# A change to a kernel

A Trainium2 kernel in raw Bass. Each change is traced through the code before it is run; then its result is given, and at the end why.

## The kernel

This version passes the check below. Parts that the changes do not touch are left out, as marked.

~~~python
from contextlib import ExitStack
import numpy as np
import concourse.bass as bass
from concourse import mybir
F32 = mybir.dt.float32
I32 = mybir.dt.int32
BF16 = mybir.dt.bfloat16
ALU = mybir.AluOpType
ACT = mybir.ActivationFunctionType
AX = mybir.AxisListType
P = 128
B, T, D = 8, 512, 256
TB = T // P
DH = D // P
# ... lines 15 to 18 left out
H2 = 16
W2 = D // H2
DI = 512
JB = DI // P
# ... lines 23 to 27 left out
MASKED = 1000000.0
VEC_LAYOUT = {}
# ... lines 30 to 50 left out
        self.eng, self.sem, self.per, self.base, self.n = eng, sem, per, b * per, 0
# ... lines 52 to 69 left out
def setup_block(nc, io, keep):
    with ExitStack() as ctx:
        sb = lambda name, shape: ctx.enter_context(nc.sbuf_tensor(name, shape, F32))
        sems = Semaphores(nc, ctx)
        sem = lambda name: sems(name)
# ... lines 75 to 81 left out
        ps = ctx.enter_context(nc.psum_tensor("su_ps", [P, 4, 2 * DH * B], F32))
        ps_gate = ctx.enter_context(nc.psum_tensor("su_ps_gate", [P, 2, D], F32))
        vecs, rows, ident, ones, eps, coef = (keep[k] for k in ("vecs", "rows", "ident", "ones", "eps", "coef"))
# ... lines 85 to 87 left out
        with nc.Block("setup") as block:
# ... lines 89 to 111 left out
            def _(pe):
# ... lines 113 to 115 left out
                for l, name in enumerate(STYLE):
                    for part in range(2 * DH):
                        first = part if name in ("L0", "L2") else (part + DH) % (2 * DH)
# ... lines 119 to 131 left out
            def _(dve):
# ... lines 133 to 135 left out
                for l, name in enumerate(STYLE):
                    two = "2" if name in ("L0", "L2") else ""
                    bias = vecs[:, VEC_LAYOUT[name + "_scale_b"][0]:VEC_LAYOUT[name + "_scale_b"][0] + DH]
# ... lines 139 to 156 left out
def linear_attention(nc, io, keep):
    with ExitStack() as ctx:
        sb = lambda name, shape: ctx.enter_context(nc.sbuf_tensor("l0_" + name, shape, F32))
        sems = Semaphores(nc, ctx)
        sem = lambda name: sems("l0_" + name)
        pb = lambda name: ctx.enter_context(nc.psum_tensor("l0_" + name, [P, 2, T], F32))
        vecs, rows, ident, ones, eps, coef = (keep[k] for k in ("vecs", "rows", "ident", "ones", "eps", "coef"))
# ... lines 164 to 167 left out
        mask_add = sb("mask_add", [1, 2, T])
# ... lines 169 to 172 left out
        stats, moments, rstd = sb("stats", [P, TB, 6]), sb("moments", [P, TB, 2]), sb("rstd", [P, TB])
        stats2, moments2, rstd2 = sb("stats2", [P, TB, 6]), sb("moments2", [P, TB, 2]), sb("rstd2", [P, TB])
# ... lines 175 to 187 left out
        moments_ok, rstd_ok, xn_ok, xn_tr, xnT_ok, madd_ok = (
            sem("moments"), sem("rstd"), sem("xn"), sem("xn_tr"), sem("xnT"), sem("madd"))
        q_mm, k_mm, v_mm, q_sub, q_exp, q_ok, kmax_ok, kexp_ok, k_tr, ktok_ok, v_ok, rks_ok = (
            sem("q_mm"), sem("k_mm"), sem("v_mm"), sem("q_sub"), sem("q_exp"), sem("q_ok"), sem("kmax"), sem("kexp"),
            sem("k_tr"), sem("ktok"), sem("v_ok"), sem("rks"))
        att_mm, att_ok, q_tr, qT_ok, y_mm, m2_ok, rstd2_ok, yn_ok, yn_tr, hT_ok, o_mm, res_ok, a_steps, v_steps = (
            sem("att_mm"), sem("att_ok"), sem("q_tr"), sem("qT_ok"), sem("y_mm"), sem("m2"), sem("rstd2"), sem("yn"),
            sem("yn_tr"), sem("hT"), sem("o_mm"), sem("res"), sem("a_steps"), sem("v_steps"))
# ... lines 196 to 199 left out
        with nc.Block("layer0") as block:
# ... lines 201 to 289 left out
            def _(act):
                act.sem_inc(hT_ok, 1)
                act.wait_ge(w_in, 32)
                with act.Fori(0, B // 2) as pair:
                    for p in range(2):
# ... lines 295 to 300 left out
                        for h in range(DH):
                            last = act.activation(xnT[:, h, :], ps_t[:, h, :], ACT.Identity, scale=vec(vecs, "L0_ln_w")[:, h:h + 1],
                                                  bias=vec(vecs, "L0_ln_b")[:, h:h + 1])
# ... lines 304 to 323 left out
                        for h in range(DH):
                            last = act.activation(hT[:, h, :], ps_t[:, h, :], ACT.Silu, scale=coef[:, 0, 0, h, bass.ds(b, 1)],
                                                  bias=coef[:, 0, 1, h, bass.ds(b, 1)])
# ... lines 327 to 329 left out
            def _(pe):
                pe.wait_ge(w_in, 32)
                with pe.Fori(0, B // 2) as pair:
                    for p in range(2):
# ... lines 334 to 346 left out
                        def project(dst, src, weight, bias):
                            for t in range(TB):
                                for k in range(DH):
                                    pe.matmul(dst[:, t, :], src[:, k, t * P:(t + 1) * P], weight[:, k, :], start=(k == 0), stop=False)
                                last = pe.matmul(dst[:, t, :], ones[0:1, 0:P], bias, start=False, stop=True)
                            return last
# ... lines 353 to 402 left out
def mamba(nc, io, keep, layer, src, dst, gathered):
# ... lines 404 to 406 left out
    with ExitStack() as ctx:
        sb = lambda name, shape, dt=F32: ctx.enter_context(nc.sbuf_tensor(pre + name, shape, dt))
        sems = Semaphores(nc, ctx)
        sem = lambda name: sems(pre + name)
        vecs, ident, eps, coef = (keep[k] for k in ("vecs", "ident", "eps", "coef"))
# ... lines 412 to 415 left out
        stats, moments, rstd = sb("stats", [P, TB, 6]), sb("moments", [P, TB, 2]), sb("rstd", [P, TB])
# ... lines 417 to 441 left out
        ps_y = ctx.enter_context(nc.psum_tensor(pre + "ps_y", [P, JB, T], F32))
        ps_dbu = ctx.enter_context(nc.psum_tensor(pre + "ps_dbu", [P, DBU_RING, T], F32))
        misc = ctx.enter_context(nc.psum_tensor(pre + "misc", [P, T], F32))
        w_ld, a_exp_ok, pad_ok, x_ld, idx_ld, idx_ok = sem("w_ld"), sem("a_exp"), sem("pad"), sem("x_ld"), sem("idx_ld"), sem("idx_ok")
        mom_ok, rstd_ok, xn_ok, xn_tr, mod_ok = sem("mom"), sem("rstd"), sem("xn"), sem("xn_tr"), sem("mod")
# ... lines 447 to 453 left out
        y_ok, yg_ok, out_mm, og_ok, res_ld, res_ok, stored, y_st, yr_ld = (
# ... lines 455 to 459 left out
        def first(b):
            return isinstance(b, int) and b == 0
        def early(b):
            return isinstance(b, int) and b < 2
# ... lines 464 to 470 left out
        with nc.Block(f"layer{layer}") as block:
# ... lines 472 to 535 left out
            def _(act):
                act.activation(a_neg[:], vec(vecs, L + "_A_log"), ACT.Exp).then_inc(a_exp_ok, 1)
                act.wait_ge(a_ok, 1)
                def ln_rstd(b):
                    chain = Chain(act, prep_a, 2, b)
                    act.wait_ge(mom_ok, b + 1)
                    chain.link(act.activation(rstd[:], moments[:, :, 1], ACT.Ln, bias=eps[:]))
                    act.activation(rstd[:], rstd[:], ACT.Exp, scale=-0.5).then_inc(rstd_ok, 1)
                    return chain
                def mod(b, half):
                    act.wait_ge(xn_tr, b * DH + half + 1)
                    act.activation(modT[:, half, :], misc[:], ACT.Identity, scale=coef[:, li, 0, half, bass.ds(b, 1)],
                                   bias=coef[:, li, 1, half, bass.ds(b, 1)]).then_inc(mod_ok, 1)
# ... lines 549 to 609 left out
            def _(dve):
# ... lines 611 to 616 left out
                def ln_stats(b):
                    dve.wait_ge(x_ld, (b + 1) * 16 * x_loads)
                    for t in range(TB):
                        last = dve.bn_stats(stats[:, t, :], x_in[:, t, :])
                    last.then_inc(prep_v, 1)
                    dve.wait_ge(prep_v, b * PREP_V + 1)
                    dve.sem_inc(passed_v, 1)
                    for t in range(TB):
                        last = dve.bn_aggr(moments[:, t, :], stats[:, t, :])
                    last.then_inc(mom_ok, 1)
                def ln_apply(b):
                    dve.wait_ge(rstd_ok, b + 1)
                    for t in range(TB):
                        last = dve.tensor_scalar(x_in[:, t, :], x_in[:, t, :], moments[:, t, 0:1], rstd[:, t:t + 1], ALU.subtract, ALU.mult)
                    last.then_inc(xn_ok, 1)
# ... lines 632 to 696 left out
            def _(pool):
                pool.sem_inc(hc_ok, CREDIT)
                pool.sem_inc(res_ok, CREDIT)
                if gathered:
                    pool.wait_ge(idx_ld, 32)
                def gather_x(b):
                    if not first(b):
                        pool.wait_ge(xn_tr, b * DH)
                        pool.sem_inc(passed_p, 1)
                        pool.tensor_scalar(idx_x[:], idx_x[:], float(T), None, ALU.add).then_inc(idx_ok, 1)
                        pool.wait_ge(idx_ok, b)
                        pool.sem_inc(passed_p, 1)
                    for t in range(TB):
                        pool.indirect_dma_start(x_in[:, t, :], None, src[:, :], bass.IndirectOffsetOnAxis(ap=idx_x[:, t:t + 1], axis=0)).then_inc(x_ld, 16)
                def silu_gate(b, p):
                    pool.wait_ge(u_ok, b * 2 + 2)
                    for j in range(JB):
                        pool.wait_ge(y_ok, b * JB + j + 1)
                        pool.tensor_tensor(y[:, j, :], y[:, j, :], z[:, p, j, :], ALU.mult).then_inc(yg_ok, 1)
                def residual(b, tp):
# ... lines 717 to 719 left out
                    pool.tensor_tensor(res[:, 2 * tp:2 * tp + 2, :], res[:, 2 * tp:2 * tp + 2, :], og[:, tp, :, :], ALU.add).then_inc(res_ok, 1)
                def gather_y(b, p):
                    pool.wait_ge(y_st, b * OUT_PARTS * 16 + OUT_PARTS * 16 + 16)
                    pool.wait_ge(res_ok, b + CREDIT)
                    pool.sem_inc(passed_p, 1)
                    for t in range(TB):
                        pool.indirect_dma_start(y_rows[:, t, :], None, y_dram[p], bass.IndirectOffsetOnAxis(ap=idx[:, t:t + 1], axis=0)).then_inc(yr_ld, 16)
                def residual_rows(b):
                    pool.wait_ge(yr_ld, (b + 1) * 16 * TB)
                    pool.wait_ge(res_ld, b * 16 + 16)
                    pool.tensor_tensor(res[:], res[:], y_rows[:], ALU.add).then_inc(res_ok, 1)
                def body(b, p, has_post, has_prep):
                    for s in range(UNITS):
# ... lines 733 to 744 left out
                        pool.tensor_tensor(hc[:, s % HC_RING, :], h[:, s % H_RING, :], c_all[:, (n // C_GROUP) % 2, n % C_GROUP, :], ALU.mult).then_inc(hc_ok, 1)
# ... lines 746 to 756 left out
            def _(pe):
                pe.wait_ge(w_ld, 16 * 5)
                pe.sem_inc(dbu_ok, CREDIT)
                pe.sem_inc(sum_ok, CREDIT)
                pe.sem_inc(out_mm, 1)
                def xn_half(b, half, after_post):
                    pe.wait_ge(xn_ok, b + 1)
                    if half:
                        pe.wait_ge(mod_ok, b * DH + 1)
                    elif after_post:
                        pe.wait_ge(og_ok, b * OUT_PARTS - OUT_PARTS)
                    elif not first(b):
                        pe.wait_ge(duT_ok, b * TB)
                    for t in range(TB):
                        last = pe.transpose(misc[:, t * P:(t + 1) * P], x_in[:, t, half * P:(half + 1) * P], ident[:])
                    last.then_inc(xn_tr, 1)
# ... lines 773 to 793 left out
                def dt_proj(b, p, j):
# ... lines 795 to 798 left out
                    pe.matmul(misc[:], w_dt[:, j * P:(j + 1) * P], x_dbl[0:R, p, :], start=True, stop=True).then_inc(dt_mm, 1)
# ... lines 800 to 828 left out
                def add_unit(b, s, has_post):
                    n, j = s // JB, s % JB
                    if n == 0 and has_post:
                        pe.wait_ge(y_ok, b * JB - JB + j + 1)
                    pe.wait_ge(hc_ok, b * UNITS + s + 1 + CREDIT)
                    pe.matmul(ps_y[:, j, :], ident[:], hc[:, s % HC_RING, :], start=(n == 0), stop=(n == N - 1), skip_group_check=True).then_inc(sum_ok, 1)
                LAG = 3
                def body(b, p, has_post, has_prep):
                    for s in range(UNITS):
# ... lines 838 to 841 left out
                        for t in range(TB):
                            last = pe.transpose(ps_dbu[:, dbu_slot(s), t * P:(t + 1) * P], dub[:, n % 2, t, j * P:(j + 1) * P], ident[:])
                        last.then_inc(dbu_ok, 1)
                        if s >= LAG:
                            add_unit(b, s - LAG, has_post)
                        if has_post and s in (6, 10):
                            out_proj(b - 1, (s - 6) // 4)
                        if has_prep:
                            prep_step(s, b + 1, 1 - p, has_post)
                    for s in range(UNITS - LAG, UNITS):
                        add_unit(b, s, has_post)
                for s in range(UNITS):
                    prep_step(s, 0, 0, False)
                batches(pe, body)
                for tp in range(OUT_PARTS):
                    out_proj(B - 1, tp)
        sems.clear(f"layer{layer}_clear")
# ... lines 859 to 864 stand in the diff
MASK_AT = len(Q_PARTS) * W2
MAX_AT = MASK_AT + 3
STACK = MAX_AT + 3
HALF_USES = PAIRS * TB // 2
def softmax_attention(nc, io, keep):
    with ExitStack() as ctx:
        sb = lambda name, shape, dt=F32: ctx.enter_context(nc.sbuf_tensor("l2_" + name, shape, dt))
        sems = Semaphores(nc, ctx)
        sem = lambda name: sems("l2_" + name)
        vecs, rows, ident, ones, eps, coef = (keep[k] for k in ("vecs", "rows", "ident", "ones", "eps", "coef"))
# ... lines 875 to 896 stand in the diff
        ps_y = ctx.enter_context(nc.psum_tensor("l2_ps_y", [P, T], F32))
        misc = ctx.enter_context(nc.psum_tensor("l2_misc", [P, T], F32))
        w_ld, fill_ok, mask_ok, mask_p1, mask_p2, mask_p3, mask_st = (
            sem("w_ld"), sem("fill"), sem("mask"), sem("mask_p1"), sem("mask_p2"), sem("mask_p3"), sem("mask_st"))
        x_ld, mom_ok, rstd_ok, xn_ok, xn_tr, xnT_ok = sem("x_ld"), sem("mom"), sem("rstd"), sem("xn"), sem("xn_tr"), sem("xnT")
# ... lines 902 to 910 stand in the diff
        st_ok, ln_a, ln_b, passed = sem("st"), sem("ln_a"), sem("ln_b"), sem("passed")
        OUT = TB // 2
        def row(name):
            r = ROWS.index(name)
# ... lines 915 to 921 stand in the diff
            return isinstance(b, int) and b < 2
        def batches(body):
            def one(eng):
                body(0, 0, False, True, True)
                with eng.Fori(0, 2) as two:
# ... lines 927 to 929 left out
                body(B - 2, (B - 2) % 2, True, True, False)
                body(B - 1, (B - 1) % 2, True, False, False)
            return one
        with nc.Block("layer2") as block:
            @block.sync
# ... lines 935 to 941 stand in the diff
                        sp.wait_ge(xn_tr, b * DH)
                    sp.dma_start(x_in[:], rows_of(io["x2"], b)).then_inc(x_ld, 16)
                def parts_out(b, p):
                    sp.wait_ge(p3_ok, b * 2 * DH + 2 * DH)
                    for i in range(2):
                        for a in range(3):
                            sp.dma_start(io["parts"][p, i, a, :, :].rearrange("(g p) t -> p g t", p=P), parts[:, i, a, :, :]).then_inc(parts_st, 16)
                def stack(b, p):
                    sp.wait_ge(parts_st, b * 96 + 96)
                    if not early(b):
                        sp.wait_ge(exp_ok, (b - 1) * PAIRS * TB + RING)
                    for i, (dst, order) in enumerate(((qs, Q_PARTS), (ks, K_PARTS))):
                        for s, a in enumerate(order):
                            sp.dma_start(dst[s * W2:(s + 1) * W2, p, :, :], io["parts"][p, i, a, :, :].rearrange("(h c) t -> c h t", c=W2)).then_inc(stack_ld, 16)
                    sp.dma_start(ks[MASK_AT:MASK_AT + 3, p, :, :], io["mask_parts"][bass.ds(b, 1), :, :].rearrange("b a t -> a b t").to_broadcast([3, H2, T])).then_inc(stack_ld, 16)
                def max_out(b, p, g):
                    sp.wait_ge(m3_ok, b * GROUPS + g + 1)
                    for a in range(3):
                        sp.dma_start(qs[MAX_AT + a:MAX_AT + a + 1, p, g * GH:(g + 1) * GH, :].rearrange("o h (t n) -> o (h t) n", n=P),
                                     m_parts[:, g, a, :]).then_inc(m_ld[g], 16)
# ... lines 962 to 964 left out
                def out(b):
                    sp.wait_ge(res_ok, b * OUT + OUT)
# ... lines 967 to 985 left out
                sp.wait_ge(mask_p3, 1)
                sp.dma_start(io["mask_parts"], mask_parts[:]).then_inc(mask_st, 16)
                sp.wait_ge(mask_st, 16)
                parts_out(0, 0)
                sp.wait_ge(fill_ok, 4)
# ... lines 991 to 997 left out
                sp.wait_ge(stored, 16 * B + 16)
            @block.gpsimd
            def _(pool):
                pool.memset(qs[MASK_AT:STACK, :, :, :], 1.0).then_inc(fill_ok, 1)
                pool.wait_ge(fill_ok, 1)
# ... lines 1003 to 1024 stand in the diff
                        last = dve.bn_stats(stats[:, t, :], x_in[:, t, :])
                    last.then_inc(st_ok, 1)
                    dve.wait_ge(st_ok, b + 1)
                    dve.sem_inc(passed, 1)
                    for t in range(TB):
                        last = dve.bn_aggr(moments[:, t, :], stats[:, t, :])
                    last.then_inc(mom_ok, 1)
                def ln_apply(b):
                    dve.wait_ge(rstd_ok, b + 1)
                    for t in range(TB):
                        last = dve.tensor_scalar(x_in[:, t, :], x_in[:, t, :], moments[:, t, 0:1], rstd[:, t:t + 1], ALU.subtract, ALU.mult)
                    last.then_inc(xn_ok, 1)
                def split(b, i, g):
# ... lines 1038 to 1048 stand in the diff
                    if not first(b):
                        dve.wait_ge(m_ld[g], b * 48)
# ... lines 1051 to 1061 stand in the diff
                    if u % (2 * TB) == 0 and not first(b):
# ... lines 1063 to 1084 stand in the diff
                    for t in range(TB):
                        last = dve.bn_aggr(moments2[:, t, :], stats2[:, t, :])
                    last.then_inc(mom2_ok, 1)
# ... lines 1088 to 1094 stand in the diff
                    dve.wait_ge(res_ld, b * 16 + 16)
                    dve.tensor_tensor(res[:, 2 * t:2 * t + 2, :], misc[:].rearrange("p (k d) -> p k d", d=D), res[:, 2 * t:2 * t + 2, :], ALU.add).then_inc(res_ok, 1)
                @batches
                def run(b, p, has_post, has_next, has_after):
                    n = 0
                    for i in range(2 * HALF_USES):
                        n += 1
                        if i < HALF_USES:
                            maximum(b, HALF_USES + i, n % RING)
                            n += 1
# ... lines 1105 to 1125 stand in the diff
                    ln_apply(b)
                    for i in range(2):
                        for g in range(DH):
                            split(b, i, g)
                stage_a(0)
                for u in range(HALF_USES):
                    maximum(0, u, u % RING)
                    if u == 10:
# ... lines 1134 to 1140 stand in the diff
                    result(B - 1, t)
            @block.scalar
            def _(act):
                act.wait_ge(w_ld, 48)
                act.wait_ge(fill_ok, 4)
                act.sem_inc(exp_ok, RING)
                def ln_rstd(b, mom, mom_sem, out, step, ok):
                    act.wait_ge(mom_sem, b + 1)
                    act.activation(out[:], mom[:, :, 1], ACT.Ln, bias=eps[:]).then_inc(step, 1)
                    act.wait_ge(step, b + 1)
                    act.activation(out[:], out[:], ACT.Exp, scale=-0.5).then_inc(ok, 1)
                def xnT_half(b, h):
                    act.wait_ge(xn_tr, b * DH + h + 1)
                    act.activation(xnT[:, h, :], misc[:], ACT.Identity, scale=vec(vecs, "L2_ln_w")[:, h:h + 1],
                                   bias=vec(vecs, "L2_ln_b")[:, h:h + 1]).then_inc(xnT_ok, 1)
                def first_part(b, i, g):
                    act.wait_ge(qk_mm, b * 2 * DH + i * DH + g + 1)
                    if i == 0 and g == 0 and not first(b):
                        act.wait_ge(parts_st, b * 96)
                    act.activation(parts[:, i, 0, g, :], misc[:], ACT.Identity, bias=vec(vecs, "L2_q_bias" if i == 0 else "L2_k_bias")[:, g:g + 1]).then_inc(p1_ok, 1)
# ... lines 1161 to 1167 stand in the diff
                    last.then_inc(v_ok, 1)
                def silu_half(b, h):
                    act.wait_ge(yn_tr, b * DH + h + 1)
                    act.activation(hT[:, h, :], misc[:], ACT.Silu, scale=coef[:, 2, 0, h, bass.ds(b, 1)],
                                   bias=coef[:, 2, 1, h, bass.ds(b, 1)]).then_inc(hT_ok, 1)
                @batches
                def run(b, p, has_post, has_next, has_after):
                    n = 0
# ... lines 1176 to 1195 stand in the diff
                        xnT_half(b, h)
                    for i in range(2):
                        for g in range(DH):
                            first_part(b, i, g)
                stage_a(0)
                for h in range(OUT):
                    v_part(0, 0, h)
                stage_a(1)
                run(act)
                ln_rstd(B - 1, moments2, mom2_ok, rstd2, ln_b, rstd2_ok)
                for h in range(DH):
                    silu_half(B - 1, h)
            @block.tensor
            def _(pe):
                pe.wait_ge(w_ld, 48)
                pe.wait_ge(fill_ok, 4)
                reader = [None]
                def take(ok, value):
                    if reader[0]:
                        pe.wait_ge(*reader[0])
                    reader[0] = (ok, value)
                def xn_half(b, h):
                    pe.wait_ge(xn_ok, b + 1)
                    take(xnT_ok, b * DH + h + 1)
                    for t in range(TB):
                        last = pe.transpose(misc[:, t * P:(t + 1) * P], x_in[:, t, h * P:(h + 1) * P], ident[:])
                    last.then_inc(xn_tr, 1)
                def project(b, i, g):
                    pe.wait_ge(xnT_ok, b * DH + DH)
                    take(rest_ok, b * 2 * DH + i * DH + g + 1)
                    weight = wq if i == 0 else wk
                    for k in range(DH):
                        last = pe.matmul(misc[:], weight[:, k, g * P:(g + 1) * P], xnT[:, k, :], start=(k == 0), stop=(k == DH - 1))
                    last.then_inc(qk_mm, 1)
                def tokens(src, weight, bias, h):
                    for t in (2 * h, 2 * h + 1):
                        o = misc[:, (t % 2) * D:(t % 2 + 1) * D]
                        for k in range(DH):
                            pe.matmul(o, src[:, k, t * P:(t + 1) * P], weight[:, k, :], start=(k == 0), stop=False)
                        last = pe.matmul(o, ones[0:1, 0:P], row(bias), start=False, stop=True)
                    return last
                def v_rows(b, h):
                    take(v_ok, b * OUT + h + 1)
                    tokens(xnT, wv, "L2_bv", h).then_inc(v_mm, 1)
                def max_rows(b, g):
                    pe.wait_ge(smax_ok, b * PAIRS * TB + (g + 1) * 2 * TB + RING)
                    take(mr_ok, b * GROUPS + g + 1)
                    pe.transpose(misc[0:GH * TB, 0:P], q_max[:, g, :, :].rearrange("p h t -> p (h t)"), ident[:]).then_inc(m_tr, 1)
                def yn_half(b, p, h):
# ... lines 1245 to 1266 stand in the diff
                        pe.wait_ge(stack_ld, (b + 1) * 16 * 13)
                    for i in range(2):
                        hd = 2 * pair + i
                        last = pe.matmul(ring[:, slot, i, :], qs[0:MAX_AT, p, hd, t * P:(t + 1) * P], ks[0:MAX_AT, p, hd, :], start=True, stop=True)
                    last.then_inc(s_mm, 1)
                def exp_scores(b, p, u, slot):
                    pair, t = u // TB, u % TB
                    if u % (2 * TB) == 0:
                        pe.wait_ge(m_ld[pair // 2], b * 48 + 48)
                    for i in range(2):
                        hd = 2 * pair + i
                        last = pe.matmul(ring[:, slot, i, :], ks[:, p, hd, t * P:(t + 1) * P], qs[:, p, hd, :], start=True, stop=True)
                    last.then_inc(exp_mm, 1)
                @batches
                def run(b, p, has_post, has_next, has_after):
                    U = PAIRS * TB
                    uses = []
                    def slot_free(n):
                        if n >= RING:
                            pe.wait_ge(*uses[n - RING])
# ... lines 1287 to 1294 stand in the diff
                        uses.append((exp_ok, b * U + i + 1 + RING))
                        if i < HALF_USES or has_next:
                            bb, u = (b, HALF_USES + i) if i < HALF_USES else (b + 1, i - HALF_USES)
# ... lines 1298 to 1319 stand in the diff
                        xn_half(b, h)
                    for i in range(2):
                        for g in range(DH):
                            project(b, i, g)
                stage_a(0)
                for h in range(OUT):
                    v_rows(0, h)
                for u in range(HALF_USES):
                    if u >= RING:
                        pe.wait_ge(smax_ok, u + 1)
                    max_scores(0, 0, u, u % RING)
                    if u == 9:
# ... lines 1332 to 1338 stand in the diff
                    project_out(B - 1, h)
        sems.clear("layer2_clear")
def build(nc, io):
    with ExitStack() as ctx:
        sb = lambda name, shape: ctx.enter_context(nc.sbuf_tensor(name, shape, F32))
        keep = {
            "vecs": sb("vecs", [P, NVEC]),
            "rows": sb("rows", [1, len(ROWS) * D]),
            "ident": sb("ident", [P, P]),
# ... lines 1348 to 1350 left out
            "x1_stored": [ctx.enter_context(nc.semaphore(f"x1_stored_{p}")) for p in ("even", "odd")],
# ... lines 1352 to 1411 left out
def kernel(**inputs):
# ... lines 1413 to 1415 left out
    arrays, io = {}, {}
    for name, a in _layout(inputs).items():
        arrays[f"in_{name}"] = a
        io[name] = nc.dram_tensor(f"in_{name}", a.shape, mybir.dt.from_np(a.dtype), kind="ExternalInput").ap()
    io["out"] = nc.dram_tensor("out_0_dram", (B * T, D), F32, kind="ExternalOutput").ap()
    for name in ("x1", "x2", "x3"):
        io[name] = nc.dram_tensor(name + "_dram", (B * T, D), F32).ap()
    for name in ("y_even", "y_odd"):
        io[name] = nc.dram_tensor(name + "_dram", (T, D), F32).ap()
    io["parts"] = nc.dram_tensor("parts_dram", (2, 2, 3, D, T), BF16).ap()
    io["mask_parts"] = nc.dram_tensor("mask_parts_dram", (B, 3, T), BF16).ap()
    io["gates"] = nc.dram_tensor("gates_dram", (2, B, D), F32).ap()
    io["c_rows"] = nc.dram_tensor("c_rows_dram", (2, N, T), F32).ap()
# ... lines 1429 to 1431 left out
~~~

## The check

Each version is built for the chip and then run in the instruction-level simulator with its race detector on. The run must end, and the outputs must be finite and agree with the reference within bounds. A version can fail by a data race, a semaphore race, a deadlock, NaN or inf, wrong values, a read of memory that it has not written, or a refusal by the build. The simulator fills memory that was never written with NaN and refuses most reads of bytes that still belong to an earlier tile. The race detector takes semaphore waits and drains, with what follows from them, as order. Queue order serves between TensorE's matmuls and transposes, except in the row-tile case below; on another engine it does not order a compute instruction's write after an earlier compute instruction's read, whatever the distance. It also counts as data races, when nothing orders them, two engines on one PSUM bank and 32-partition quadrant, reads included; two matmuls from different row tiles of one tiling mode into one bank and quadrant; and two Pool instructions in which different Q7 cores both read or both write the same 16 partitions, the cores being counted from each operand's start partition. A wait on an engine's compute instruction covers its earlier compute instructions. Most reads of SBUF or PSUM bytes last written under another tensor's name are refused, padding included.

## Change 1, to the kernel above

~~~diff
--- before.py
+++ after.py
@@ -859,6 +859,8 @@
 PAIRS = H2 // 2
 GROUPS = 4
 GH = H2 // GROUPS
+GU = 2 * TB
+V_COLS = P // GH
 RING = 3
 Q_PARTS = (0, 0, 1, 1, 0, 2)
 K_PARTS = (0, 1, 0, 1, 2, 0)
@@ -875,22 +877,23 @@
         w = sb("w", [P, DH, 4 * D])
         wq, wk, wv, wo = (w[:, :, i * D:(i + 1) * D] for i in range(4))
         mask_t = sb("mask_t", [P, B, TB])
-        mask_all, mask_add = sb("mask_all", [B, T]), sb("mask_add", [B, T])
         mask_parts = sb("mask_parts", [B, 3, T], BF16)
         x_in = sb("x_in", [P, TB, D])
         xnT = sb("xnT", [P, DH, T])
         stats, moments, rstd = sb("stats", [P, TB, 6]), sb("moments", [P, TB, 2]), sb("rstd", [P, TB])
         stats2, moments2, rstd2 = sb("stats2", [P, TB, 6]), sb("moments2", [P, TB, 2]), sb("rstd2", [P, TB])
         parts = sb("parts", [P, 2, 3, DH, T], BF16)
-        rest = sb("rest", [P, 2, DH, T])
+        rest = sb("rest", [P, T])
         qs, ks = sb("qs", [STACK, 2, H2, T], BF16), sb("ks", [STACK, 2, H2, T], BF16)
-        v = sb("v", [P, 2, TB, H2, W2 + 1])
+        v = sb("v", [P, 2, TB, H2, V_COLS])
         q_max = sb("q_max", [P, GROUPS, GH, TB])
         m_parts = sb("m_parts", [GH * TB, GROUPS, 3, P], BF16)
-        m_rest = sb("m_rest", [GH * TB, GROUPS, P])
-        probs = sb("probs", [P, 2, 2, TB, T])
-        inv_sum = sb("inv_sum", [P, 2, TB])
-        y = sb("y", [P, 2, TB, D])
+        m_rest = sb("m_rest", [GH * TB, P])
+        probs = sb("probs", [P, 2 * GH // 2, 2, TB, T])
+        mask_all, mask_add = probs[0:B, 0, 0, 0, :], probs[0:B, 0, 0, 1, :]
+        yT = sb("yT", [P, T])
+        inv_sum = sb("inv_sum", [P, TB, GH])
+        y = sb("y", [P, TB, D])
         hT = sb("hT", [P, DH, T])
         res = sb("res", [P, TB, D])
         ring = ctx.enter_context(nc.psum_tensor("l2_ring", [P, RING, 2, T], F32))
@@ -902,9 +905,9 @@
         qk_mm, p1_ok, rest_ok, p2_ok, p3_ok, parts_st, stack_ld = (
             sem("qk_mm"), sem("p1"), sem("rest"), sem("p2"), sem("p3"), sem("parts_st"), sem("stack_ld"))
         v_mm, v_ok = sem("v_mm"), sem("v")
-        s_mm, smax_ok, m_tr, m1_ok, mr_ok, m2p_ok, m3_ok, exp_mm, exp_ok, pv_ok, y_ok, inv_ok = (
+        s_mm, smax_ok, m_tr, m1_ok, mr_ok, m2p_ok, m3_ok, exp_mm, exp_ok, pv_ok, yt_ok, y_tr, y_ok, inv_ok = (
             sem("s_mm"), sem("smax"), sem("m_tr"), sem("m1"), sem("mr"), sem("m2p"), sem("m3"), sem("exp_mm"), sem("exp"), sem("pv"),
-            sem("y"), sem("inv"))
+            sem("yt"), sem("y_tr"), sem("y"), sem("inv"))
         m_ld = [sem(f"m_ld{g}") for g in range(GROUPS)]
         st2_ok, mom2_ok, rstd2_ok, yn_ok, yn_tr, hT_ok, o_mm, res_ld, res_ok, stored = (
             sem("st2"), sem("mom2"), sem("rstd2"), sem("yn"), sem("yn_tr"), sem("hT"), sem("o_mm"), sem("res_ld"), sem("res"), sem("stored"))
@@ -915,7 +918,7 @@
             return rows[:, r * D:(r + 1) * D]
         def rows_of(ap, b):
             return ap[bass.ds(b * T, T), :].rearrange("(k p) d -> p k d", p=P)
-        y_bank = ps_y[:, 0:2 * TB * (W2 + 1)].rearrange("p (h t c) -> p h t c", h=2, c=W2 + 1)
+        y_tok = misc[:].rearrange("p (t h c) -> p t h c", h=GH, c=V_COLS)
         def first(b):
             return isinstance(b, int) and b == 0
         def early(b):
@@ -935,7 +938,7 @@
             def _(sp):
                 sp.dma_start(w[:], io["L2_w"]).then_inc(w_ld, 16)
                 sp.dma_start(mask_t[:], io["mask2_t"]).then_inc(w_ld, 16)
-                sp.dma_start(mask_all[:], io["mask2_k"]).then_inc(w_ld, 16)
+                sp.dma_start(mask_all, io["mask2_k"]).then_inc(w_ld, 16)
                 sp.sem_inc(stored, 16)
                 def load_x(b):
                     if not first(b):
@@ -1003,22 +1006,21 @@
                 pool.memset(ks[MASK_AT:STACK, :, :, :], -1.0).then_inc(fill_ok, 1)
                 for p in range(2):
                     pool.wait_ge(fill_ok, 2 + p)
-                    pool.memset(v[:, p, :, :, W2], 1.0).then_inc(fill_ok, 1)
+                    pool.memset(v[:, p, :, :, W2:V_COLS], 1.0).then_inc(fill_ok, 1)
             @block.vector
             def _(dve):
                 dve.sem_inc(smax_ok, RING)
-                dve.sem_inc(y_ok, 1)
                 dve.wait_ge(fill_ok, 4)
                 dve.wait_ge(w_ld, 48)
-                dve.tensor_scalar(mask_add[:], mask_all[:], 1.0, MASKED, ALU.subtract, ALU.mult).then_inc(mask_ok, 1)
+                dve.tensor_scalar(mask_add, mask_all, 1.0, MASKED, ALU.subtract, ALU.mult).then_inc(mask_ok, 1)
                 dve.wait_ge(mask_ok, 1)
-                dve.tensor_copy(mask_parts[:, 0, :], mask_add[:]).then_inc(mask_p1, 1)
+                dve.tensor_copy(mask_parts[:, 0, :], mask_add).then_inc(mask_p1, 1)
                 dve.wait_ge(mask_p1, 1)
-                dve.tensor_tensor(mask_add[:], mask_add[:], mask_parts[:, 0, :], ALU.subtract).then_inc(mask_ok, 1)
+                dve.tensor_tensor(mask_add, mask_add, mask_parts[:, 0, :], ALU.subtract).then_inc(mask_ok, 1)
                 dve.wait_ge(mask_ok, 2)
-                dve.tensor_copy(mask_parts[:, 1, :], mask_add[:]).then_inc(mask_p2, 1)
+                dve.tensor_copy(mask_parts[:, 1, :], mask_add).then_inc(mask_p2, 1)
                 dve.wait_ge(mask_p2, 1)
-                dve.tensor_tensor(mask_parts[:, 2, :], mask_add[:], mask_parts[:, 1, :], ALU.subtract).then_inc(mask_p3, 1)
+                dve.tensor_tensor(mask_parts[:, 2, :], mask_add, mask_parts[:, 1, :], ALU.subtract).then_inc(mask_p3, 1)
                 def ln_stats(b):
                     dve.wait_ge(x_ld, b * 16 + 16)
                     for t in range(TB):
@@ -1038,11 +1040,13 @@
                     n = b * 2 * DH + i * DH + g + 1
                     bias = vec(vecs, "L2_q_bias" if i == 0 else "L2_k_bias")[:, g:g + 1]
                     dve.wait_ge(p1_ok, n)
-                    dve.scalar_tensor_tensor(rest[:, i, g, :], misc[:], bias, parts[:, i, 0, g, :], ALU.add, ALU.subtract).then_inc(rest_ok, 1)
+                    if not (first(b) and i + g == 0):
+                        dve.wait_ge(p3_ok, n - 1)
+                    dve.scalar_tensor_tensor(rest[:], misc[:], bias, parts[:, i, 0, g, :], ALU.add, ALU.subtract).then_inc(rest_ok, 1)
                     dve.wait_ge(rest_ok, n)
-                    dve.tensor_copy(parts[:, i, 1, g, :], rest[:, i, g, :]).then_inc(p2_ok, 1)
+                    dve.tensor_copy(parts[:, i, 1, g, :], rest[:]).then_inc(p2_ok, 1)
                     dve.wait_ge(p2_ok, n)
-                    dve.tensor_tensor(parts[:, i, 2, g, :], rest[:, i, g, :], parts[:, i, 1, g, :], ALU.subtract).then_inc(p3_ok, 1)
+                    dve.tensor_tensor(parts[:, i, 2, g, :], rest[:], parts[:, i, 1, g, :], ALU.subtract).then_inc(p3_ok, 1)
                 def max_parts(b, g):
                     n = b * GROUPS + g + 1
                     dve.wait_ge(m_tr, n)
@@ -1051,11 +1055,13 @@
                     ps = misc[0:GH * TB, 0:P]
                     dve.tensor_copy(m_parts[:, g, 0, :], ps).then_inc(m1_ok, 1)
                     dve.wait_ge(m1_ok, n)
-                    dve.tensor_tensor(m_rest[:, g, :], ps, m_parts[:, g, 0, :], ALU.subtract).then_inc(mr_ok, 1)
+                    if not (first(b) and g == 0):
+                        dve.wait_ge(m3_ok, n - 1)
+                    dve.tensor_tensor(m_rest[:], ps, m_parts[:, g, 0, :], ALU.subtract).then_inc(mr_ok, 1)
                     dve.wait_ge(mr_ok, n)
-                    dve.tensor_copy(m_parts[:, g, 1, :], m_rest[:, g, :]).then_inc(m2p_ok, 1)
+                    dve.tensor_copy(m_parts[:, g, 1, :], m_rest[:]).then_inc(m2p_ok, 1)
                     dve.wait_ge(m2p_ok, n)
-                    dve.tensor_tensor(m_parts[:, g, 2, :], m_rest[:, g, :], m_parts[:, g, 1, :], ALU.subtract).then_inc(m3_ok, 1)
+                    dve.tensor_tensor(m_parts[:, g, 2, :], m_rest[:], m_parts[:, g, 1, :], ALU.subtract).then_inc(m3_ok, 1)
                 def maximum(b, u, slot):
                     pair, t = u // TB, u % TB
                     dve.wait_ge(s_mm, b * PAIRS * TB + u + 1)
@@ -1063,22 +1069,25 @@
                         dve.wait_ge(m_tr, (b - 1) * GROUPS + pair // 2 + 1)
                     i = 2 * (pair % 2)
                     dve.tensor_reduce(q_max[:, pair // 2, i:i + 2, t], ring[:, slot, :, :], AX.X, ALU.max).then_inc(smax_ok, 1)
-                def quotient(b, p, pair):
-                    n = b * PAIRS + pair + 1
-                    dve.wait_ge(pv_ok, n)
-                    if pair == 0 and not early(b):
-                        dve.wait_ge(yn_ok, b - 1)
-                    dve.reciprocal(inv_sum[:], y_bank[:, :, :, W2]).then_inc(inv_ok, 1)
+                def products_out(b, g):
+                    n = b * GROUPS + g
+                    dve.wait_ge(pv_ok, n + 1)
+                    if not (first(b) and g == 0):
+                        dve.wait_ge(y_tr, n)
+                    dve.tensor_copy(yT[:], ps_y[:]).then_inc(yt_ok, 1)
+                def quotient(b, p, g):
+                    n = b * GROUPS + g + 1
+                    dve.wait_ge(y_tr, n)
+                    if g == 0 and not first(b):
+                        dve.wait_ge(yn_tr, b * DH)
+                    dve.reciprocal(inv_sum[:], y_tok[:, :, :, W2]).then_inc(inv_ok, 1)
                     dve.wait_ge(inv_ok, n)
-                    for i in range(2):
-                        c = (2 * pair + i) * W2
-                        last = dve.tensor_tensor(y[:, p, :, c:c + W2], y_bank[:, i, :, 0:W2],
-                                                 inv_sum[:, i, :].unsqueeze(2).to_broadcast([P, TB, W2]), ALU.mult)
-                    last.then_inc(y_ok, 1)
+                    dve.tensor_tensor(y[:, :, g * GH * W2:(g + 1) * GH * W2].rearrange("p t (h c) -> p t h c", c=W2), y_tok[:, :, :, 0:W2],
+                                      inv_sum[:].unsqueeze(3).to_broadcast([P, TB, GH, W2]), ALU.mult).then_inc(y_ok, 1)
                 def ln2_stats(b, p):
-                    dve.wait_ge(y_ok, b * PAIRS + PAIRS + 1)
-                    for t in range(TB):
-                        last = dve.bn_stats(stats2[:, t, :], y[:, p, t, :])
+                    dve.wait_ge(y_ok, b * GROUPS + GROUPS)
+                    for t in range(TB):
+                        last = dve.bn_stats(stats2[:, t, :], y[:, t, :])
                     last.then_inc(st2_ok, 1)
                     dve.wait_ge(st2_ok, b + 1)
                     dve.sem_inc(passed, 1)
@@ -1088,7 +1097,7 @@
                 def ln2_apply(b, p):
                     dve.wait_ge(rstd2_ok, b + 1)
                     for t in range(TB):
-                        last = dve.tensor_scalar(y[:, p, t, :], y[:, p, t, :], moments2[:, t, 0:1], rstd2[:, t:t + 1], ALU.subtract, ALU.mult)
+                        last = dve.tensor_scalar(y[:, t, :], y[:, t, :], moments2[:, t, 0:1], rstd2[:, t:t + 1], ALU.subtract, ALU.mult)
                     last.then_inc(yn_ok, 1)
                 def result(b, t):
                     dve.wait_ge(o_mm, b * OUT + t + 1)
@@ -1105,21 +1114,23 @@
                         elif has_next:
                             maximum(b + 1, i - HALF_USES, n % RING)
                             n += 1
-                        if i % TB == 3 and i > TB: quotient(b, p, i // TB - 1)
+                        if i in (14, 22, 30): products_out(b, i // GU - 1)
+                        if i in (15, 23, 31): quotient(b, p, i // GU - 1)
                         if i == 2: max_parts(b, 1)
                         if has_post:
-                            if i == 3: quotient(b - 1, 1 - p, PAIRS - 1)
-                            if i == 4: ln2_stats(b - 1, 1 - p)
-                            if i == 6: ln2_apply(b - 1, 1 - p)
-                            if i in (13, 14): result(b - 1, i - 13)
+                            if i == 6: products_out(b - 1, GROUPS - 1)
+                            if i == 7: quotient(b - 1, 1 - p, GROUPS - 1)
+                            if i == 8: ln2_stats(b - 1, 1 - p)
+                            if i == 10: ln2_apply(b - 1, 1 - p)
                         if i == 10: max_parts(b, 2)
+                        if has_post and i in (16, 17): result(b - 1, i - 16)
                         if i == 18: max_parts(b, 3)
                         if has_after:
-                            if i == 10: ln_stats(b + 2)
-                            if i == 12: ln_apply(b + 2)
-                            if i in (20, 22): split(b + 2, 0, (i - 20) // 2)
-                            if i == 24: split(b + 2, 1, 0)
-                            if i == 28: split(b + 2, 1, 1)
+                            if i == 12: ln_stats(b + 2)
+                            if i == 15: ln_apply(b + 2)
+                            if i in (20, 21): split(b + 2, 0, i - 20)
+                            if i == 22: split(b + 2, 1, 0)
+                            if i == 24: split(b + 2, 1, 1)
                         if i == 26 and has_next: max_parts(b + 1, 0)
                 def stage_a(b):
                     ln_stats(b)
@@ -1134,7 +1145,8 @@
                         max_parts(0, 0)
                 stage_a(1)
                 run(dve)
-                quotient(B - 1, (B - 1) % 2, PAIRS - 1)
+                products_out(B - 1, GROUPS - 1)
+                quotient(B - 1, (B - 1) % 2, GROUPS - 1)
                 ln2_stats(B - 1, (B - 1) % 2)
                 ln2_apply(B - 1, (B - 1) % 2)
                 for t in range(OUT):
@@ -1161,7 +1173,7 @@
                 def v_part(b, p, h):
                     act.wait_ge(v_mm, b * OUT + h + 1)
                     if h == 0 and not early(b):
-                        act.wait_ge(pv_ok, (b - 1) * PAIRS)
+                        act.wait_ge(pv_ok, (b - 1) * GROUPS)
                     for t in (2 * h, 2 * h + 1):
                         last = act.activation(v[:, p, t, :, 0:W2], misc[:, (t % 2) * D:(t % 2 + 1) * D].rearrange("p (h c) -> p h c", c=W2), ACT.Copy,
                                               scale=mask_t[:, bass.ds(b, 1), t])
@@ -1176,20 +1188,20 @@
                     for i in range(2 * HALF_USES):
                         pair, t = i // TB, i % TB
                         act.wait_ge(exp_mm, b * PAIRS * TB + i + 1)
-                        if t == 0 and not (first(b) and pair < 2):
-                            act.wait_ge(pv_ok, b * PAIRS + pair - 1)
-                        act.activation(probs[:, pair % 2, :, t, :], ring[:, n % RING, :, :], ACT.Exp).then_inc(exp_ok, 1)
+                        if i % GU == 0 and not (first(b) and i < 2 * GU):
+                            act.wait_ge(pv_ok, b * GROUPS + i // GU - 1)
+                        act.activation(probs[:, pair % GH, :, t, :], ring[:, n % RING, :, :], ACT.Exp).then_inc(exp_ok, 1)
                         n += 2 if i < HALF_USES or has_next else 1
-                        if has_next and i in (4, 6): v_part(b + 1, 1 - p, (i - 4) // 2)
+                        if has_next and i in (4, 5): v_part(b + 1, 1 - p, i - 4)
                         if has_post:
-                            if i == 5: ln_rstd(b - 1, moments2, mom2_ok, rstd2, ln_b, rstd2_ok)
-                            if i in (9, 11): silu_half(b - 1, (i - 9) // 2)
+                            if i == 9: ln_rstd(b - 1, moments2, mom2_ok, rstd2, ln_b, rstd2_ok)
+                            if i in (13, 14): silu_half(b - 1, i - 13)
                         if has_after:
-                            if i == 11: ln_rstd(b + 2, moments, mom_ok, rstd, ln_a, rstd_ok)
-                            if i in (16, 17): xnT_half(b + 2, i - 16)
-                            if i in (19, 21): first_part(b + 2, 0, (i - 19) // 2)
-                            if i == 23: first_part(b + 2, 1, 0)
-                            if i == 27: first_part(b + 2, 1, 1)
+                            if i == 14: ln_rstd(b + 2, moments, mom_ok, rstd, ln_a, rstd_ok)
+                            if i in (17, 18): xnT_half(b + 2, i - 17)
+                            if i in (20, 21): first_part(b + 2, 0, i - 20)
+                            if i == 22: first_part(b + 2, 1, 0)
+                            if i == 24: first_part(b + 2, 1, 1)
                 def stage_a(b):
                     ln_rstd(b, moments, mom_ok, rstd, ln_a, rstd_ok)
                     for h in range(DH):
@@ -1245,22 +1257,29 @@
                     pe.wait_ge(yn_ok, b + 1)
                     take(hT_ok, b * DH + h + 1)
                     for t in range(TB):
-                        last = pe.transpose(misc[:, t * P:(t + 1) * P], y[:, p, t, h * P:(h + 1) * P], ident[:])
+                        last = pe.transpose(misc[:, t * P:(t + 1) * P], y[:, t, h * P:(h + 1) * P], ident[:])
                     last.then_inc(yn_tr, 1)
                 def project_out(b, h):
                     pe.wait_ge(hT_ok, b * DH + DH)
                     take(res_ok, b * OUT + h + 1)
                     tokens(hT, wo, "L2_b_out", h).then_inc(o_mm, 1)
-                def times_v(b, p, pair):
-                    pe.wait_ge(exp_ok, b * PAIRS * TB + (pair + 1) * TB + RING)
-                    pe.wait_ge(v_ok, b * OUT + OUT)
-                    pe.wait_ge(y_ok, b * PAIRS + pair + 1)
-                    for i in range(2):
-                        for t in range(TB):
-                            for m in range(TB):
-                                last = pe.matmul(y_bank[:, i, t, :], probs[:, pair % 2, i, m, t * P:(t + 1) * P], v[:, p, m, 2 * pair + i, :],
-                                                 start=(m == 0), stop=(m == TB - 1))
-                    last.then_inc(pv_ok, 1)
+                def times_v(b, p, g, m):
+                    if m == 0:
+                        pe.wait_ge(exp_ok, b * PAIRS * TB + (g + 1) * GU + RING)
+                        pe.wait_ge(v_ok, b * OUT + OUT)
+                        if not (first(b) and g == 0):
+                            pe.wait_ge(yt_ok, b * GROUPS + g)
+                    for i in range(GH):
+                        last = pe.matmul(ps_y[i * V_COLS:(i + 1) * V_COLS, :], v[:, p, m, g * GH + i, :], probs[:, (2 * g + i // 2) % GH, i % 2, m, :],
+                                         start=(m == 0), stop=(m == TB - 1))
+                    if m == TB - 1:
+                        last.then_inc(pv_ok, 1)
+                def turn(b, g):
+                    pe.wait_ge(yt_ok, b * GROUPS + g + 1)
+                    take(y_ok, b * GROUPS + g + 1)
+                    for t in range(TB):
+                        last = pe.transpose(misc[:, t * P:(t + 1) * P], yT[:, t * P:(t + 1) * P], ident[:])
+                    last.then_inc(y_tr, 1)
                 def max_scores(b, p, u, slot):
                     pair, t = u // TB, u % TB
                     if u == 0:
@@ -1287,8 +1306,8 @@
                         else:
                             pe.wait_ge(exp_ok, b * U + RING)
                             pe.wait_ge(smax_ok, b * U + HALF_USES + RING)
-                    if has_after and not first(b):
-                        reader[0] = (rest_ok, b * 2 * DH + 4 * DH)
+                    if not first(b):
+                        reader[0] = (y_ok, b * GROUPS - 1)
                     for i in range(U):
                         slot_free(len(uses))
                         exp_scores(b, p, i, len(uses) % RING)
@@ -1298,22 +1317,22 @@
                             slot_free(len(uses))
                             max_scores(bb, p if i < HALF_USES else 1 - p, u, len(uses) % RING)
                             uses.append((smax_ok, bb * U + u + 1 + RING))
-                        if i % TB == 1:
-                            if i > TB:
-                                times_v(b, p, i // TB - 1)
-                            elif has_post:
-                                times_v(b - 1, 1 - p, PAIRS - 1)
+                        if has_post and 2 <= i < 2 + TB: times_v(b - 1, 1 - p, GROUPS - 1, i - 2)
+                        if i >= GU and 2 <= i % GU < 2 + TB: times_v(b, p, i // GU - 1, i % GU - 2)
                         if i == 1: max_rows(b, 1)
-                        if has_next and i in (3, 5): v_rows(b + 1, (i - 3) // 2)
-                        if has_post and i in (8, 10): yn_half(b - 1, 1 - p, (i - 8) // 2)
+                        if has_next and i in (3, 4): v_rows(b + 1, i - 3)
+                        if has_post and i == 6: turn(b - 1, GROUPS - 1)
                         if i == 9: max_rows(b, 2)
-                        if has_post and i in (12, 13): project_out(b - 1, i - 12)
-                        if has_after and i in (15, 16): xn_half(b + 2, i - 15)
+                        if has_post and i in (12, 13): yn_half(b - 1, 1 - p, i - 12)
+                        if i in (14, 22, 30): turn(b, i // GU - 1)
+                        if has_post and i in (15, 16): project_out(b - 1, i - 15)
+                        if has_after and i == 17: xn_half(b + 2, 0)
                         if i == 17: max_rows(b, 3)
                         if has_after:
-                            if i in (18, 20): project(b + 2, 0, (i - 18) // 2)
-                            if i == 22: project(b + 2, 1, 0)
-                            if i == 26: project(b + 2, 1, 1)
+                            if i == 18: xn_half(b + 2, 1)
+                            if i in (19, 20): project(b + 2, 0, i - 19)
+                            if i == 21: project(b + 2, 1, 0)
+                            if i == 23: project(b + 2, 1, 1)
                         if has_next and i == 25: max_rows(b + 1, 0)
                 def stage_a(b):
                     for h in range(DH):
@@ -1332,7 +1351,9 @@
                         max_rows(0, 0)
                 stage_a(1)
                 run(pe)
-                times_v(B - 1, (B - 1) % 2, PAIRS - 1)
+                for m in range(TB):
+                    times_v(B - 1, (B - 1) % 2, GROUPS - 1, m)
+                turn(B - 1, GROUPS - 1)
                 for h in range(DH):
                     yn_half(B - 1, (B - 1) % 2, h)
                 for h in range(OUT):
~~~

### Trace

1. The hunks in order.
 - Constants: GU = 8, V_COLS = 128 // 4 = 32.
 - Buffers: `rest` and `m_rest` shrink, `v` widens to 32 columns, `probs` doubles to four pair slots, `mask_all`/`mask_add` move into `probs`, `yT` is new, `y` becomes single.
 - Semaphores `yt_ok` and `y_tr` are new. `y_tok` views `misc` as (t h c).
 - The sync load takes `mask_all`; the pool fills v columns 16 to 31.
 - Vector: the `y_ok` credit goes, `split` and `max_parts` gain waits, `products_out` is new, `quotient` works per group.
 - The vector schedule moves.
 - Scalar: `v_part` waits on `(b - 1) * GROUPS`, the `probs` guard is per group, and the schedule moves.
 - Tensor: `times_v` goes per (g, m) into column tiles of `ps_y`, `turn` is new, and the reader seed, schedule and tail change.

2. Do the masks in `probs` survive until used? The last read is the `mask_p3` subtraction. The first Exp waits for `exp_mm`, which follows `m_ld`, which follows `m3_ok` from later vector work. A wait on a vector instruction covers the earlier ones, so the mask reads are finished before the overwrite, and the tensor name is the same.

3. Space in layer 2, per partition: probs 65,536; qs and ks 65,536; v 16,384; parts 12,288; w 8,192; x_in, xnT, y, hT and res 20,480; rest and yT 4,096; mask_parts and m_parts 6,144; small ones about 1.2 KiB. That is about 199,900 bytes. The length of ROWS, and so the size of `keep`, is left out, so the total cannot be formed.

4. Does the product map correctly? lhsT is v [128 keys, 32] and rhs is probs [128 keys, 512]. Head g*4+i lies in pair 2g + i//2, matching `(2 * g + i // 2) % GH, i % 2`. The outputs start at partitions 0, 32, 64 and 96, legal column tiles with one bank's 512 columns. By the Trainium skill's PSUM page, `first_mm` clears only the bank and the written quadrants, so the four groups open at once do not clear one another. The group check itself is not shown.

5. Are the operands of `quotient` legal? `y_tok[:, :, :, W2]` is [P, 4, 4], like `inv_sum`. The multiply has one PSUM input and three free dimensions, which the three 3-D patterns named for the two-tensor form hold. Columns 16 to 31 of v are ones, so column 16 holds the sum.

6. Does `misc` stay ordered across loop bodies? The last tensor use in a body is `turn(b, 2)` at i = 30, with reader `y_ok` = 4b + 3. The next body seeds `(y_ok, b * GROUPS - 1)` = 4(b−1) + 3. The seed is right.

7. Is `probs` overwritten too early? Group g reuses the half of group g−2. The guard `pv_ok, b * PAIRS`-style count is now `b * GROUPS + i // GU - 1` = 4b + g − 1, which includes group (b, g−2). At b = 1, i = 0 it asks for 3, reached by `times_v(0, 2, 3)` at i = 29 of body 0. At i = 8 it asks for 4, reached at i = 5 of body 1 if that step runs.

8. Does the v overwrite guard fit the new schedule? `v_part(b + 1, 1 - p, 0)` at scalar i = 4 waits `v_mm` and, unless `early`, `act.wait_ge(pv_ok, (b - 1) * GROUPS)` with its own b one larger, so 4b in body terms. That asks for group (b−1, 3), correctly, since v[1−p] still serves batch b−1. The question is when the tensor engine can supply it.

9. `pv_ok` rises only `if m == TB - 1`. For group (b−1, 3) the tensor body runs `times_v(b - 1, 1 - p, GROUPS - 1, i - 2)` for i = 2, 3, 4, 5, so m = 3 falls at i = 5. `v_rows(b + 1, i - 3)` runs at i = 3 and 4, after `times_v` in each step.

10. Body 0: b + 1 = 1 is early, so there is no `pv_ok` wait. The scalar engine does both v parts. `times_v` in this body covers g = 0, 1, 2, so `pv_ok` ends at 3.

11. The next body, b = 1, runs inside `Fori`; `early` is false for a symbolic index.
 - Tensor i = 2: `times_v(0, 3, 0)`. i = 3: m = 1, then `v_rows(2, 0)`, which leaves reader `(v_ok, 5)`.
 - Tensor i = 4: m = 2, then `v_rows(2, 1)`, whose `take` issues `pe.wait_ge(v_ok, 5)`.
 - Scalar i = 4: after exp 4, `v_part(2, ·, 0)` waits `pv_ok` ≥ (2 − 1)·4 = 4. `pv_ok` is 3.
 - The missing increment belongs to `times_v(0, 3, 3)` at tensor i = 5, behind the blocked `take`.
 The tensor engine waits for `v_ok` = 5, which only this `v_part` gives; the scalar engine waits for `pv_ok` = 4, which only the tensor engine gives. Each stream is in order for waits, so neither moves.

12. Could a credit or another increment break it? The printed scalar start adds only to `exp_ok`, the vector start only to `smax_ok` and the mask semaphores, and the tensor start has waits alone. The lines building the `Fori` bodies are left out, but the explicit `body(B - 2, ..., True, True, False)` has the same cycle: b = 6, `v_part(7)` needs 24, while 23 groups are done and the 24th is at i = 5. Previously the product ran whole at i = 1, before `v_rows` at 3 and 5, so the same guard was met.

13. Are the other new waits cyclic? `products_out` at 6, 14, 22, 30 follows `times_v` ending at 5, 13, 21, 29. `turn` waits on `yt_ok` of the same step, whose maximum was issued earlier. `quotient` follows at 7, 15, 23, 31. The `split` wait on `p3_ok` n − 1 concerns the preceding vector work. These close.

14. Weighing: numerics, PSUM regions and `misc` hand-offs trace clean, and the group check and the space total stay unproved. The cycle between `take(v_ok)` at i = 4 and `pv_ok` at i = 5 holds on every schedule. The forecast is a hang in the first body after batch 0, with semaphores `l2_v` and `l2_pv` both short by one.

Verdict before the run: it deadlocks (chance of passing: 4 in 100).

### Result

The version deadlocked.

~~~text
DeadlockException: Deadlock detected!
simulate(): machine quiescent with 30 timeline(s) still parked — deadlock:
  Core 0: PE waits for ACT, ACT waits for PE.
  The program has branches, so an instruction said to be still to come may never run.
  Core 0: PE is stuck at I-11681 (Matmult, kernel.py:1246): l2_v (Sem224) is 4 and must be >= 5. ACT I-10383 (Activation, kernel.py:1178) would add 1, but comes 3 instructions after I-21428, where ACT is stuck; 7 more instructions would add to it.
  Core 0: ACT is stuck at I-21428 (FusedRegOps, just before kernel.py:1178): l2_pv (Sem234) is 3 and must be >= 4. PE I-11700 (Matmult, kernel.py:1273) would add 1, but
~~~

## Trying a fix

Step 11 found this cycle. PE at `v_rows(b + 1, 1)` wants l2_v 5 but has 4; ACT in `v_part` wants l2_pv 4 but has 3. The missing l2_pv increment, named at PE I-11700, is `times_v(0, 3, 3)` at i = 5. Both engines' value-row steps must come later.

~~~diff
--- before.py
+++ after.py
@@ -1193,5 +1193,5 @@
                         act.activation(probs[:, pair % GH, :, t, :], ring[:, n % RING, :, :], ACT.Exp).then_inc(exp_ok, 1)
                         n += 2 if i < HALF_USES or has_next else 1
-                        if has_next and i in (4, 5): v_part(b + 1, 1 - p, i - 4)
+                        if has_next and i in (8, 9): v_part(b + 1, 1 - p, i - 8)
                         if has_post:
                             if i == 9: ln_rstd(b - 1, moments2, mom2_ok, rstd2, ln_b, rstd2_ok)
@@ -1321,6 +1321,6 @@
                         if i >= GU and 2 <= i % GU < 2 + TB: times_v(b, p, i // GU - 1, i % GU - 2)
                         if i == 1: max_rows(b, 1)
-                        if has_next and i in (3, 4): v_rows(b + 1, i - 3)
                         if has_post and i == 6: turn(b - 1, GROUPS - 1)
+                        if has_next and i in (7, 8): v_rows(b + 1, i - 7)
                         if i == 9: max_rows(b, 2)
                         if has_post and i in (12, 13): yn_half(b - 1, 1 - p, i - 12)
~~~

The product ends at i = 5 and `turn` runs at 6, so `v_rows` at 7 and 8 finds `pv_ok` at 4b. `quotient` at 7 frees `misc`; `v_part` at 8 and 9 frees it before the second `v_rows` and `max_rows(b, 2)`. No count or buffer changes. The later `turn`, `project_out` and `split` hand-offs also close by recount. What remains is a wrong value or race that the early hang hid. Chance of passing: 80 in 100.

The patched version passed the check.

The run confirms that the cycle is gone and that no race or wrong value lay behind it; the patched version was not run on a chip. The patch cures the fault and keeps the split product, giving up the overlap of the value rows with its steps. "must come later" is too strong: finishing that product before `v_rows` at i = 3 would also satisfy the guard. No other printed place needs mending.

## Why change 1 failed

The rule comes from code and message: a wait in an engine's stream holds back what follows it, so an increment that a consumer must have before it signals cannot lie behind the producer's wait for that signal. The original kernel had the same kind of guard, but ran that product whole at i = 1, before `v_rows` at 3 and 5. A chip would hang too: the Trainium skill's page on debugging hangs lists unsatisfiable semaphore waits as a cause.

The trace in hindsight. The trace's forecast of a deadlock was right. Steps 8 to 11 decided it, and the message bears out their counts. Step 12's 24 against 23 holds for b = 6, though the run stopped before that body. The patched version settles the doubts left open in steps 3 and 4, the space total and the group check, since it changes neither and passed. Step 12 leaned on the unprinted loop-building lines only lightly; the message's values fit b = 1.

To carry over. When a change spreads one product over several steps so that its completion increment comes later, recheck every consumer scheduled between the old and the new place, above all where the producing engine itself waits on that consumer.
